# A change to a kernel

A Trainium2 kernel in raw Bass. Each change is traced through the code before it is run; then its result is given, and at the end why.

## The inputs

The reference program's inputs, by name, type and shape:

~~~text
x: float32 [50000, 128]
src: int32 [25000]
dst: int32 [25000]
edge_attr_32: float32 [25000, 32]
node_vec: float32 [50000]
L0_gnn_mW1: float32 [290, 128]
L0_gnn_mb1: float32 [128]
L0_gnn_mW2: float32 [128, 128]
L0_gnn_mb2: float32 [128]
L0_gnn_uW1: float32 [257, 128]
L0_gnn_ub1: float32 [128]
L0_gnn_uW2: float32 [128, 128]
L0_gnn_ub2: float32 [128]
L0_gnn_ln_gamma: float32 [128]
L0_gnn_ln_beta: float32 [128]
~~~

## The kernel

This version passes the check below. Parts that the changes do not touch are left out, as marked.

~~~python
from contextlib import ExitStack
import concourse.bass as bass
from concourse import mybir
P = 128
H = 128
EDGE_DIM = 32
NODES = 50000
EDGES = 25000
EPS = 1e-5
E_TILES = 4
E_STEP = E_TILES * P
EDGE_STEPS = -(-EDGES // E_STEP)
EDGES_PAD = EDGE_STEPS * E_STEP
EDGE_PAIRS = -(-EDGE_STEPS // 2)
EDGE_COLS = EDGES_PAD // P
N_TILES = 8
N_STEP = N_TILES * P
NODE_STEPS = -(-NODES // N_STEP)
NODES_PAD = NODE_STEPS * N_STEP
NODE_BLOCKS = NODE_STEPS * N_TILES
ROW = H + 1
FEAT = EDGE_DIM + 2
COORDS = 2 * E_TILES
MSG_ROW = H + 1
WINDOW = 112
SEARCH = 256
PER_LANE = 4
LANES = NODE_BLOCKS // PER_LANE
LANE_EDGES = PER_LANE * E_STEP // N_TILES
SEEN = LANE_EDGES + 2 * SEARCH
MSG_ROWS = EDGES_PAD + P
NO_NODE = NODES_PAD + N_STEP
TABLE_STEPS = -(-(NO_NODE + 1 + P) // N_STEP)
TABLE_ROWS = TABLE_STEPS * N_STEP
DUMMY = TABLE_ROWS - P
POOL_TILES = 6
RING = 4
NODE_LAG = 4
BEFORE_FLAG = 1
MAGIC = 0x5F3759DF
ROOT_SCALE, ROOT_A, ROOT_B = 0.7233932484367724, (-3.0692141, 2.756387), (-0.65370209, 0.8934843)
C_IDENT, C_LOWER = 0, P
C_BOUND = 2 * P
C_SEARCH = C_BOUND + PER_LANE + 1
C_BASE = C_SEARCH + PER_LANE + 1
C_DUMMY = C_BASE + NODE_BLOCKS
C_COLS = C_DUMMY + 1
WHOLE, EDGES_ONLY, NODES_ONLY = "whole", "edges", "nodes"
def wait(eng, semaphore, count):
    if isinstance(count, int) and count <= 0:
        return
    eng.wait_ge(semaphore, count)
def wait_apart(eng, semaphore, count, passed):
    if isinstance(count, int) and count <= 0:
        return
    eng.wait_ge(semaphore, count)
    eng.sem_inc(passed, 1)
class Step:
    def __init__(self, n, phase, quarter):
        self.n = n
        self.slot = phase % RING
        self.fills4 = quarter + phase // RING
        self.half = phase % 2
        self.fills2 = 2 * quarter + phase // 2
    def pair(self):
        return self.fills2
class Iteration:
    def __init__(self, mode, phase, quarter):
        self.mode = mode
        self.phase, self.quarter = phase, quarter
        self.n = RING * quarter + phase
        self.edges, self.nodes = mode != NODES_ONLY, mode != EDGES_ONLY
        self.lag = NODE_LAG if mode == WHOLE else RING
    def _step(self, shift, steps, present):
        n = self.n + shift
        if not present or (isinstance(n, int) and not 0 <= n < steps):
            return None
        return Step(n, self.phase + shift, self.quarter)
    def edge(self, shift):
        return self._step(shift, EDGE_STEPS, self.edges)
    def node(self, shift):
        return self._step(shift - self.lag, NODE_STEPS, self.nodes)
    def edges_upto(self, shift):
        if not self.edges:
            return EDGE_STEPS
        n = self.n + shift + 1
        return min(max(n, 0), EDGE_STEPS) if isinstance(n, int) else n
    def nodes_upto(self, shift):
        if not self.nodes:
            return 0
        n = self.n - self.lag + shift + 1
        return min(max(n, 0), NODE_STEPS) if isinstance(n, int) else n
    def begins_nodes(self):
        return isinstance(self.n, int) and self.n == (BEFORE_FLAG if self.mode == WHOLE else 0)
    def stats_before(self):
        return self.n + (EDGE_STEPS - 1 if self.mode == NODES_ONLY else 0)
PIPELINES = {WHOLE: (9, 45, NODE_STEPS + NODE_LAG + 2),
             EDGES_ONLY: (8, 44, EDGE_STEPS + 3),
             NODES_ONLY: (8, 48, NODE_STEPS + RING + 2)}
def run_pipeline(eng, mode, body, begin=0):
    first, last, total = PIPELINES[mode]
    for n in range(begin, first):
        body(Iteration(mode, n % RING, n // RING))
    with eng.Fori(first // RING, last // RING) as quarter:
        for phase in range(first % RING, first % RING + RING):
            body(Iteration(mode, phase, quarter))
    for n in range(last, total):
        body(Iteration(mode, n % RING, n // RING))
def gnn_layer(nc, rows, x_steps, ends, dst_all, dst_seen, attr, node_vec, mW1, mb1, mW2, mb2, uW1, ub1, uW2, ub2,
              gamma, beta, consts, iota_row, out):
    f32, bf16, i32 = mybir.dt.float32, mybir.dt.bfloat16, mybir.dt.int32
    ALU, ACT, AX = mybir.AluOpType, mybir.ActivationFunctionType, mybir.AxisListType
    ends_v = ends.rearrange("(s p) c -> s p c", p=P)
    attr_v = attr.rearrange("(s f) c -> s f c", f=EDGE_DIM)
    x_v = x_steps.rearrange("(s p) (j f) -> s p j f", p=P, j=N_TILES)
    out_v = out.rearrange("(s p) (j f) -> s p j f", p=P, j=N_TILES)
    coord_v = node_vec.rearrange("(s o j p) -> s o j p", o=1, j=N_TILES, p=P)
    msgs = nc.dram_tensor("msgs", (MSG_ROWS, MSG_ROW), f32, kind="Internal").ap()
    msgs_v = msgs[0:EDGES_PAD, :].rearrange("(s p t) f -> s p t f", p=P, t=E_TILES)
    first_dram = nc.dram_tensor("first_dram", (LANES, PER_LANE), i32, kind="Internal").ap()
    table = nc.dram_tensor("table", (TABLE_ROWS, H), f32, kind="Internal").ap()
# ... lines 122 to 124 left out
    with ctx:
        def sb(name, shape, dt=f32):
            return ctx.enter_context(nc.sbuf_tensor(name, shape, dt))
        def pb(name, shape, dt=f32):
            return ctx.enter_context(nc.psum_tensor(name, shape, dt))
        def sem(name):
            return ctx.enter_context(nc.semaphore(name))
# ... lines 132 to 161 left out
        msg = [sb(f"msg{b}", [P, E_TILES, MSG_ROW]) for b in range(RING)]
        x_in = [sb(f"x_in{b}", [P, N_TILES, H]) for b in range(RING)]
        x_beta = [sb(f"x_beta{b}", [P, N_TILES, H]) for b in range(RING)]
        x_norm = [sb(f"x_norm{b}", [P, N_TILES, H]) for b in range(2)]
# ... lines 166 to 170 left out
        centred = sb("centred", [P, N_TILES, H])
        y_out = [sb(f"y_out{b}", [P, N_TILES, H]) for b in range(2)]
        NS = 3 * N_TILES
        stats = sb("stats", [P, NS, 6])
# ... lines 175 to 205 left out
        msg_stored = [sem(f"msg_stored{b}") for b in range(RING)]
        x_loaded = [sem(f"x_loaded{b}") for b in range(RING)]
        coord_loaded = [sem(f"coord_loaded{b}") for b in range(2)]
        msg_loaded = [[sem(f"msg_loaded{b}{h}") for h in range(2)] for b in range(2)]
        stored = [sem(f"stored{b}") for b in range(2)]
        dst_copied, ends_norm_ready = sem("dst_copied"), sem("ends_norm_ready")
        ends_transposed, ends_copied = sem("ends_transposed"), sem("ends_copied")
        hidden_e_summed, hidden_e_ready = sem("hidden_e_summed"), sem("hidden_e_ready")
        msg_summed, msg_ready = sem("msg_summed"), sem("msg_ready")
        x_beta_low_ready, x_beta_high_ready, x_norm_ready = sem("x_beta_low_ready"), sem("x_beta_high_ready"), sem("x_norm_ready")
        x_transposed, x_copied = sem("x_transposed"), sem("x_copied")
        match_ready, iota_loaded = sem("match_ready"), sem("iota_loaded")
        hidden_n_summed, hidden_n_ready = sem("hidden_n_summed"), sem("hidden_n_ready")
        update_summed, centred_ready, out_ready = sem("update_summed"), sem("centred_ready"), sem("out_ready")
        y_mean_ready, half_out = sem("y_mean_ready"), sem("half_out")
        ends_stats, x_stats, y_stats = sem("ends_stats"), sem("x_stats"), sem("y_stats")
        stat_ops, rstd_ready = sem("stat_ops"), sem("rstd_ready")
        table_cleared, lone_loaded, lone_equal_ready = sem("table_cleared"), sem("lone_loaded"), sem("lone_equal_ready")
        lone_repeats_ready, lone_row_ready = sem("lone_repeats_ready"), sem("lone_row_ready")
        lone_summed, lone_sums_ready, lone_scattered = sem("lone_summed"), sem("lone_sums_ready"), sem("lone_scattered")
        no_messages = sem("no_messages")
        agg_loaded = [sem(f"agg_loaded{b}") for b in range(2)]
        block = ctx.enter_context(nc.Block())
        def load_flag(eng):
            eng.wait_ge(flag_known, 1)
            return eng.value_load(sorted_near[0:1, 0:1], min_val=0, max_val=1)
        N_FOLD, N_WEIGHTS, N_LATE = 6, 5, 2
        def run_steps(eng, body, scatter=None, after_first=None):
            for n in range(BEFORE_FLAG):
                body(Iteration(EDGES_ONLY, n, 0))
            if after_first:
                after_first()
            flag = load_flag(eng)
            with eng.If(flag > 0):
                run_pipeline(eng, WHOLE, body, BEFORE_FLAG)
            with eng.Else():
                run_pipeline(eng, EDGES_ONLY, body, BEFORE_FLAG)
                if scatter:
                    scatter()
                run_pipeline(eng, NODES_ONLY, body)
        @block.sync
        def _(sp):
            def load_edges(s):
                b = s.slot
                for past in (b, b + 1):
                    wait_apart(sp, gathered[past], s.fills4 * 32 * E_TILES, sp_passed)
                wait_apart(sp, dst_copied, s.n - RING + 2, sp_passed)
                sp.dma_start(end_idx[b // 2][:, :, :, :].rearrange("p s t c -> p (s t c)"), ends_v[s.pair()]).then_inc(edge_loaded[b // 2], 16)
            def load_attr(s):
                b = s.slot
                wait_apart(sp, hidden_e_summed, s.n - RING + 2, sp_passed)
                sp.dma_start(feat_t[b // 2][0:EDGE_DIM, :, :].rearrange("f s e -> f (s e)"), attr_v[s.pair()]).then_inc(attr_loaded[b // 2], 16)
            def move_coords(s):
                b = s.slot
                wait_apart(sp, coords_copied, s.n + 1, sp_passed)
                wait_apart(sp, hidden_e_summed, s.n - RING + 1, sp_passed)
                for side in range(2):
                    sp.dma_start(feat_t[b // 2][EDGE_DIM + side:EDGE_DIM + side + 1, b % 2, :].rearrange("o (t p) -> o t p", p=P),
                                 coords[b][side * E_TILES:(side + 1) * E_TILES, :]).then_inc(coords_moved[b], 16)
            def load_nodes(k):
                b = k.slot
                wait_apart(sp, x_norm_ready, k.n - RING + 1, sp_passed)
                wait_apart(sp, x_beta_low_ready, k.n - RING + 1, sp_passed)
                wait_apart(sp, x_beta_high_ready, k.n - RING + 1, sp_passed)
                sp.dma_start(x_in[b][:, :, :], x_v[k.n]).then_inc(x_loaded[b], 16)
            def store_nodes(k):
                wait_apart(sp, out_ready, k.n + 1, sp_passed)
                if isinstance(k.n, int) and k.n == NODE_STEPS - 1:
                    tail = slice(N_TILES // 2, N_TILES)
                    sp.dma_start(out_v[k.n][:, tail, :], y_out[k.half][:, tail, :]).then_inc(stored[k.half], 16)
                else:
                    sp.dma_start(out_v[k.n], y_out[k.half][:, :, :]).then_inc(stored[k.half], 16)
            def body(it):
                soon, k, done, e, own = it.node(1), it.node(0), it.node(-2), it.edge(-2), it.edge(-1)
                def load_ahead():
                    if further := it.node(5):
                        if it.begins_nodes():
                            for n in range(further.n):
                                load_nodes(Step(n, n, 0))
                        load_nodes(further)
                def load_pairs():
                    if (s := it.edge(2)) and s.slot % 2 == 0:
                        load_edges(s)
                    if (s := it.edge(0)) and s.slot % 2 == 0:
                        load_attr(s)
                def store_messages():
                    if not e:
                        return
                    wait_apart(sp, dst_copied, e.n + 1, sp_passed)
                    wait_apart(sp, msg_ready, e.n + 1, sp_passed)
                    sp.dma_start(msgs_v[e.n], msg[e.slot][:, :, :]).then_inc(msg_stored[e.slot], 16)
                def load_row():
                    if not soon:
                        return
                    wait_apart(sp, hidden_n_summed, 2 * soon.n - 2, sp_passed)
                    sp.dma_start(match[soon.half][WINDOW:WINDOW + 1, :, :], coord_v[soon.n]).then_inc(coord_loaded[soon.half], 16)
                def find_windows():
                    if not soon or it.mode != WHOLE:
                        return None
                    if isinstance(soon.n, int) and soon.n == 0:
                        sp.wait_ge(first_loaded, 16)
                        sp.wait_ge(tail_cleared, 16)
                        sp.wait_ge(msg_stored[0], 16)
                    return [sp.value_load(first_edge[0:1, bass.ds(N_TILES * soon.n + j, 1)]) for j in range(N_TILES)]
                def load_windows(firsts):
                    if not soon:
                        return
                    if it.mode == WHOLE:
                        if past := it.edge(2 - NODE_LAG):
                            wait_apart(sp, msg_stored[past.slot], 16 * (past.fills4 + 1), sp_passed)
                        for j in range(N_TILES):
                            sp.dma_start(msg_in[soon.half][0:WINDOW, j, :], msgs[bass.ds(firsts[j], WINDOW), :]).then_inc(
                                msg_loaded[soon.half][2 * j // N_TILES], 16)
                        return
                    if isinstance(soon.n, int) and soon.n == 0:
                        sp.wait_ge(lone_scattered, 16 * EDGE_COLS)
                    sp.dma_start(agg_in[soon.half][:, :, :], table_v[soon.n]).then_inc(agg_loaded[soon.half], 16)
                if not k:
                    load_ahead()
                    if own:
                        move_coords(own)
                    load_pairs()
                    firsts = find_windows()
                    store_messages()
                    load_row()
                    load_windows(firsts)
                else:
                    if own:
                        move_coords(own)
                    store_messages()
                    load_row()
                    load_windows(find_windows())
                    load_ahead()
                    load_pairs()
                if done:
                    if isinstance(done.n, int) and done.n == NODE_STEPS - 1:
                        sp.wait_ge(half_out, 1)
                        sp.dma_start(out_v[done.n][:, 0:N_TILES // 2, :], y_out[done.half][:, 0:N_TILES // 2, :]).then_inc(stored[done.half], 16)
                    store_nodes(done)
            def scatter():
                sp.wait_ge(first_loaded, 16)
                sp.wait_ge(tail_cleared, 16)
                for b in range(RING):
                    sp.wait_ge(msg_stored[b], 16 * len(range(b, EDGE_STEPS, RING)))
                with sp.Fori(0, TABLE_STEPS) as s:
                    sp.dma_start(table_clear[s], zeros[:, :, :]).then_inc(table_cleared, 16)
                with sp.Fori(0, EDGE_COLS) as i:
                    sp.wait_ge(lone_scattered, 16 * i)
                    sp.dma_start(lone_msg[:, :], msgs[bass.ds(P * i, P), :]).then_inc(lone_loaded, 16)
                    sp.dma_start(lone_own[:, :], dst_all.rearrange("(i p o) -> i p o", p=P, o=1)[i]).then_inc(lone_loaded, 16)
                    sp.dma_start(lone_dst[:, :], dst_all.rearrange("(i p) -> i p", p=P)[bass.ds(i, 1), :].broadcast_to([P, P])).then_inc(lone_loaded, 16)
            load_edges(Step(0, 0, 0))
            sp.dma_start(seen[:, :], dst_seen).then_inc(seen_loaded, 16)
            sp.dma_start(const[:, :], consts).then_inc(consts_loaded, 16)
            sp.wait_ge(zeros_made, 1)
            sp.dma_start(msgs[EDGES_PAD:MSG_ROWS, :], zeros[:, 0:2, :].rearrange("p a b -> p (a b)")[:, 0:MSG_ROW]).then_inc(tail_cleared, 16)
            sp.wait_ge(first_ready, 1)
            sp.dma_start(first_dram, first_i[:, :]).then_inc(first_stored, 16)
            sp.wait_ge(first_stored, 16)
            sp.dma_start(first_edge[:, :], first_dram.rearrange("(o a) b -> o (a b)", o=1)).then_inc(first_loaded, 16)
            run_steps(sp, body, scatter)
            for b in range(2):
                sp.wait_ge(stored[b], 16 * ((NODE_STEPS + 1 - b) // 2 + (b == (NODE_STEPS - 1) % 2)))
        @block.gpsimd
        def _(pool):
            nc.gpsimd.memset(zeros[:, :, :], 0.0).then_inc(zeros_made, 1)
            def gather(s, t, side, dst):
                nc.gpsimd.indirect_dma_start(
                    out=dst, out_offset=None, in_=rows,
                    in_offset=bass.IndirectOffsetOnAxis(ap=end_idx[s.slot // 2][:, s.slot % 2, t, side:side + 1], axis=0),
                ).then_inc(gathered[s.slot], 16)
            def body(it):
                new, later = it.edge(0), it.node(2)
                if new:
                    wait_apart(pool, edge_loaded[new.slot // 2], (new.fills4 + 1) * 16, pool_passed)
                    wait_apart(pool, ends_norm_ready, new.n - RING + 1, pool_passed)
                    wait_apart(pool, coords_turned, new.n - RING + 1, pool_passed)
                    for t in range(E_TILES):
                        gather(new, t, 0, ends_in[new.slot][:, 0, t, :])
                        gather(new, t, 1, ends_in[new.slot][:, 1, t, :])
                if later and it.node(0):
                    pool.wait_ge(x_loaded[later.slot], 16 * (later.fills4 + 1))
                    if isinstance(later.n, int) and later.n == 2:
                        pool.wait_ge(late_loaded, 16 * N_LATE)
                    wait(pool, out_ready, later.n - RING + 1)
                    if isinstance(later.n, int) and later.n == 2:
                        pool.wait_ge(x_beta_low_ready, 2)
                    else:
                        wait(pool, match_ready, 2 * later.n - 2)
                    nc.gpsimd.tensor_tensor(x_beta[later.slot][:, 0:POOL_TILES, :], x_in[later.slot][:, 0:POOL_TILES, :],
                                            beta_row[:, :, :].broadcast_to([P, POOL_TILES, H]), ALU.add).then_inc(x_beta_low_ready, 1)
            def scatter():
                pool.wait_ge(table_cleared, 16 * TABLE_STEPS)
                with pool.Fori(0, EDGE_COLS) as i:
                    wait_apart(pool, lone_row_ready, i + 1, pool_passed)
                    wait_apart(pool, lone_sums_ready, i + 1, pool_passed)
                    nc.gpsimd.indirect_dma_start(
                        out=table, out_offset=bass.IndirectOffsetOnAxis(ap=lone_row[:, 0:1], axis=0),
                        in_=lone_sums[:, :], in_offset=None, compute_op=ALU.add,
                    ).then_inc(lone_scattered, 16)
# ... lines 406 to 412 left out
        def _(pe):
            def cols(t):
                return slice(t * P, (t + 1) * P)
            pe.wait_ge(consts_loaded, 16)
            pe.wait_ge(worst_ready, 1)
# ... lines 418 to 429 left out
            def body(it):
                near, k, own, e = it.node(1), it.node(0), it.edge(-1), it.edge(-2)
                def begin_messages():
                    if not e:
                        return
                    pe.wait_ge(ends_copied, e.n + 1)
                    wait(pe, msg_ready, e.n)
                    nc.tensor.matmul(ps_e[:, :], w_src[:, :], ends_t[:, 0:E_STEP], start=True, stop=False)
                    nc.tensor.matmul(ps_e[:, :], w_dst[:, :], ends_t[:, E_STEP:], start=False, stop=False)
                    pe.wait_ge(attr_loaded[e.slot // 2], (e.fills4 + 1) * 16)
                    pe.wait_ge(coords_moved[e.slot], (e.fills4 + 1) * 32)
                    nc.tensor.matmul(ps_e[:, :], w_feat[:, :], feat_t[e.slot // 2][:, e.slot % 2, :], start=False, stop=True).then_inc(hidden_e_summed, 1)
                def turn_coords():
                    if not own:
                        return
                    pe.wait_ge(gathered[own.slot], (own.fills4 + 1) * 32 * E_TILES)
                    wait(pe, coords_copied, own.n)
                    nc.tensor.transpose(ps_f[0:COORDS, 0:P], ends_in[own.slot][:, :, :, H].rearrange("p s t -> p (s t)"), ident).then_inc(coords_turned, 1)
                def turn_nodes(edges_copied):
                    if not near:
                        return
                    pe.wait_ge(x_norm_ready, near.n + 1)
                    wait(pe, x_copied, near.n)
                    wait(pe, ends_copied, edges_copied)
                    for j in range(N_TILES):
                        last = nc.tensor.transpose(ps_t[:, cols(j)], x_norm[near.half][:, j, :], ident)
                    last.then_inc(x_transposed, 1)
                def end_messages():
                    if not e:
                        return
                    pe.wait_ge(hidden_e_ready, e.n + 1)
                    nc.tensor.matmul(ps_e[:, :], ones_bf[:, :], bias_rows[:, :, :].rearrange("p t h -> p (t h)"), start=True, stop=False)
                    for t in range(E_TILES):
                        last = nc.tensor.matmul(ps_e[:, cols(t)], hidden_e[:, cols(t)], w_fold[:, :], start=False, stop=t == E_TILES - 1)
                    last.then_inc(msg_summed, 1)
                def turn_ends(nodes_copied):
                    if not own:
                        return
                    pe.wait_ge(ends_norm_ready, own.n + 1)
                    wait(pe, ends_copied, own.n)
                    wait(pe, x_copied, nodes_copied)
                    for t in range(2 * E_TILES):
                        last = nc.tensor.transpose(ps_t[:, cols(t)], ends_norm[own.half][:, t, :], ident)
                    last.then_inc(ends_transposed, 1)
# ... lines 474 to 485 left out
                pe.wait_ge(coord_loaded[k.half], 16 * (k.fills2 + 1))
                if isinstance(k.n, int) and k.n == 0:
                    pe.wait_ge(coord_rows_loaded, 32)
                if it.mode == NODES_ONLY:
                    pe.wait_ge(agg_loaded[k.half], 16 * (k.fills2 + 1))
                for half in range(2):
                    tiles = range(half * E_TILES, (half + 1) * E_TILES)
                    bank = slice(half * E_STEP, (half + 1) * E_STEP)
                    wait(pe, hidden_n_ready, 2 * k.n - 1 + half)
                    nc.tensor.matmul(ps_hid[:, bank], w_node[:, :], h_t[k.half][:, bank], start=True, stop=False)
                    pe.wait_ge(match_ready, 2 * k.n + 1 + half)
                    for j in tiles:
                        last = nc.tensor.matmul(ps_hid[:, cols(j)], msg_in[k.half][0:WINDOW + 1, j, 0:H], match[k.half][0:WINDOW + 1, j, :],
                                                start=False, stop=j == tiles[-1] and it.mode == WHOLE)
                        if it.mode == NODES_ONLY:
                            last = nc.tensor.matmul(ps_hid[:, cols(j)], agg_in[k.half][:, j, :], ident, is_transpose=True,
                                                    start=False, stop=j == tiles[-1])
                    last.then_inc(hidden_n_summed, 1)
                turn_ends(it.nodes_upto(1))
                for half in range(2):
                    wait(pe, centred_ready, 2 * k.n - 1 + half)
                    pe.wait_ge(hidden_n_ready, 2 * k.n + 1 + half)
                    tiles = range(half * E_TILES, (half + 1) * E_TILES)
                    for j in tiles:
                        nc.tensor.matmul(ps_upd[:, cols(j)], hidden_n[:, cols(j)], w_out[:, :], start=j == tiles[0], stop=False)
                    for j in tiles:
                        last = nc.tensor.matmul(ps_upd[:, cols(j)], h_t[k.half][:, cols(j)], ident, is_transpose=True,
                                                start=False, stop=j == tiles[-1])
                    last.then_inc(update_summed, 1)
            def scatter():
                with pe.Fori(0, EDGE_COLS) as i:
                    pe.wait_ge(lone_equal_ready, i + 1)
                    pe.wait_ge(lone_sums_ready, i)
                    nc.tensor.matmul(ps_f[:, 0:P], lone_equal[:, :], lone_msg[:, 0:H], start=True, stop=True).then_inc(lone_summed, 1)
            run_steps(pe, body, scatter)
        @block.scalar
        def _(act):
            for dst, source in (
                    (w_msg[:, :], mW2), (w_agg[:, :], uW1[H:2 * H, :]), (w_node[:, :], uW1[0:H, :]),
                    (mb2_col[:, :], mb2.rearrange("(p o) -> p o", o=1)),
                    (b2_col[:, :], ub2.rearrange("(p o) -> p o", o=1)),
                    (ub1_col[:, :], ub1.rearrange("(p o) -> p o", o=1))):
                act.dma_start(dst, source).then_inc(fold_loaded, 16)
            for dst, source in (
                    (w_src[:, :], mW1[0:H, :]), (w_dst[:, :], mW1[H:2 * H, :]),
                    (w_feat[:, :], mW1[2 * H:2 * H + FEAT, :]),
                    (mb1_col[:, :], mb1.rearrange("(p o) -> p o", o=1)), (w_out[:, :], uW2)):
                act.dma_start(dst, source).then_inc(weights_loaded, 16)
            for b in range(2):
                act.dma_start(msg_in[b][WINDOW:WINDOW + 1, :, 0:H],
                              uW1[2 * H:2 * H + 1, :].rearrange("(o j) n -> o j n", j=1).broadcast_to([1, N_TILES, H])).then_inc(coord_rows_loaded, 16)
            act.wait_ge(fold_loaded, 16 * N_FOLD)
            nc.scalar.activation(spare[:, :], mb2_col[:, :], ACT.Silu)
            act.wait_ge(weights_multiplied, 1)
            nc.scalar.activation(w_msg_t[:, :], ps_t[:, 0:P], ACT.Copy).then_inc(weights_copied, 1)
            act.wait_ge(weights_multiplied, 2)
            nc.scalar.activation(w_fold[:, :], ps_hid[:, 0:P], ACT.Copy)
            nc.scalar.activation(fold_bias[:, 0, :], ps_hid[:, E_STEP:E_STEP + P], ACT.Copy).then_inc(weights_copied, 1)
            act.wait_ge(node_bias_ready, 1)
            act.wait_ge(weights_loaded, 16 * N_WEIGHTS)
            def body(it):
                later, near, k, own, e = it.node(2), it.node(1), it.node(0), it.edge(-1), it.edge(-2)
                was = (it.phase - 1) % RING
                def norm(dst, source, c, function=ACT.Identity):
                    return nc.scalar.activation(dst, source, function, bias=minus[was][:, c:c + 1], scale=rstd[was][:, c:c + 1])
                def activate_edges():
                    if not e:
                        return
                    act.wait_ge(hidden_e_summed, e.n + 1)
                    wait(act, msg_summed, e.n)
                    nc.scalar.activation(hidden_e[:, :], ps_e[:, :], ACT.Silu, bias=mb1_col[:, :]).then_inc(hidden_e_ready, 1)
                def copy_coords():
                    if not own:
                        return
                    act.wait_ge(coords_turned, own.n + 1)
                    wait(act, hidden_e_summed, own.n - RING + 1)
                    nc.scalar.activation(coords[own.slot][:, :], ps_f[0:COORDS, 0:P], ACT.Copy).then_inc(coords_copied, 1)
                def copy_nodes():
                    if not near:
                        return
                    act.wait_ge(x_transposed, near.n + 1)
                    wait(act, update_summed, 2 * near.n - 2)
                    nc.scalar.activation(h_t[near.half][:, :], ps_t[:, :], ACT.Identity, bias=b2_col[:, :]).then_inc(x_copied, 1)
                def evict_messages():
                    if not e:
                        return
                    act.wait_ge(msg_summed, e.n + 1)
                    wait(act, msg_stored[e.slot], 16 * e.fills4)
                    nc.scalar.activation(msg[e.slot][:, :, 0:H], ps_e[:, :].rearrange("p (t h) -> p t h", t=E_TILES), ACT.Copy).then_inc(msg_ready, 1)
                def norm_ends():
                    if not own:
                        return
                    act.wait_ge(edge_loaded[own.slot // 2], (own.fills4 + 1) * 16)
                    wait(act, msg_stored[own.slot], 16 * own.fills4)
                    nc.scalar.activation(msg[own.slot][:, :, H:H + 1], end_idx[own.slot // 2][:, own.slot % 2, :, 1:2], ACT.Copy).then_inc(dst_copied, 1)
                    act.wait_ge(rstd_ready, 2 * it.stats_before())
                    act.wait_ge(gathered[own.slot], (own.fills4 + 1) * 32 * E_TILES)
                    wait(act, ends_transposed, own.n - 1)
                    for t in range(E_TILES):
                        norm(ends_norm[own.half][:, t, :], ends_in[own.slot][:, 0, t, 0:H], t)
                        last = norm(ends_norm[own.half][:, E_TILES + t, :], ends_in[own.slot][:, 1, t, 0:H], E_TILES + t)
                    last.then_inc(ends_norm_ready, 1)
                def copy_ends():
                    if not own:
                        return
                    act.wait_ge(ends_transposed, own.n + 1)
                    wait(act, hidden_e_summed, own.n)
                    nc.scalar.activation(ends_t[:, :], ps_t[:, :], ACT.Relu).then_inc(ends_copied, 1)
                def norm_nodes():
                    if not later:
                        return
                    act.wait_ge(rstd_ready, 2 * it.stats_before())
                    act.wait_ge(x_loaded[later.slot], 16 * (later.fills4 + 1))
                    wait(act, x_transposed, later.n - 1)
                    for j in range(N_TILES):
                        last = norm(x_norm[later.half][:, j, :], x_in[later.slot][:, j, :], 2 * E_TILES + j, ACT.Relu)
                    last.then_inc(x_norm_ready, 1)
                if not k:
                    copy_coords()
                    activate_edges()
                    norm_ends()
                    copy_ends()
                    evict_messages()
                    copy_nodes()
                    norm_nodes()
                    return
                activate_edges()
                copy_coords()
                copy_nodes()
                evict_messages()
                norm_ends()
                for half in range(2):
                    bank = slice(half * E_STEP, (half + 1) * E_STEP)
                    act.wait_ge(hidden_n_summed, 2 * k.n + 1 + half)
                    wait(act, update_summed, 2 * k.n - 1 + half)
                    nc.scalar.activation(hidden_n[:, bank], ps_hid[:, bank], ACT.Silu, bias=node_bias[:, :]).then_inc(hidden_n_ready, 1)
                copy_ends()
                norm_nodes()
            run_steps(act, body)
        STAT_OPS = 10
        BIAS_AT = 32
        HALF = N_TILES // 2
        X_AT = 2 * E_TILES
        Y_AT = X_AT + N_TILES
        @block.vector
        def _(dve):
            V = nc.vector
            V.memset(worst[:, :], -1.0)
            V.memset(ones[:, :], 1.0).then_inc(search_ops, 1)
            dve.wait_ge(seen_loaded, 16)
            dve.wait_ge(consts_loaded, 16)
            dve.wait_ge(search_ops, 1)
            for g in range(PER_LANE + 1):
                at = g * (LANE_EDGES // PER_LANE)
                last = V.scalar_tensor_tensor(is_below[:, g, :], seen[:, at:at + 2 * SEARCH], bound[:, g:g + 1], ones[:, :],
                                              ALU.is_lt, ALU.mult, accum_out=below[:, g:g + 1])
            V.tensor_tensor(step_down[:, :], seen[:, SEARCH:SEARCH + LANE_EDGES], seen[:, SEARCH + 1:SEARCH + LANE_EDGES + 1],
                            ALU.subtract).then_inc(search_ops, 1)
            dve.wait_ge(search_ops, 2)
            V.tensor_tensor(first_f[:, :], below[:, :], search_from, ALU.add).then_inc(search_ops, 1)
            V.tensor_reduce(wrong[:, 0:1], step_down[:, :], AX.X, ALU.max)
            V.tensor_reduce(wrong[:, 1:2], below[:, :], AX.X, ALU.max)
            V.tensor_reduce(limits[:, 0:1], below[:, :], AX.X, ALU.min).then_inc(search_ops, 1)
            dve.wait_ge(search_ops, 4)
            V.tensor_copy(first_i[:, :], first_f[:, 0:PER_LANE]).then_inc(first_ready, 1)
            V.tensor_tensor(held[:, :], first_f[:, 1:PER_LANE + 1], first_f[:, 0:PER_LANE], ALU.subtract)
            V.tensor_scalar(limits[:, 1:2], wrong[:, 1:2], -float(2 * SEARCH - 1), None, ALU.add)
            V.tensor_scalar(wrong[:, 2:3], limits[:, 0:1], -1.0, 1.0, ALU.mult, ALU.add).then_inc(search_ops, 1)
            dve.wait_ge(search_ops, 5)
            V.tensor_copy(wrong[:, 1:2], limits[:, 1:2])
            V.tensor_reduce(limits[:, 2:3], held[:, :], AX.X, ALU.max).then_inc(search_ops, 1)
            dve.wait_ge(search_ops, 6)
            V.tensor_scalar(wrong[:, 3:4], limits[:, 2:3], -float(WINDOW), None, ALU.add).then_inc(search_ops, 1)
            dve.wait_ge(search_ops, 7)
            V.tensor_reduce(worst[0:LANES, :], wrong[:, :], AX.X, ALU.max).then_inc(worst_ready, 1)
            dve.wait_ge(fold_loaded, 16 * N_FOLD)
            V.tensor_copy(mb2_cols[:, :], mb2_col[:, :].broadcast_to([P, P]))
            V.tensor_copy(b2_cols[:, :], b2_col[:, :].broadcast_to([P, P])).then_inc(biases_spread, 1)
            dve.wait_ge(worst_turned, 1)
            V.tensor_reduce(worst_all[:, :], ps_t[0:1, E_STEP:E_STEP + P], AX.X, ALU.max).then_inc(search_ops, 1)
            dve.wait_ge(search_ops, 8)
            V.tensor_scalar(sorted_near[:, :], worst_all[:, :], 0.0, None, ALU.is_le).then_inc(flag_known, 1)
            dve.wait_ge(weights_multiplied, 2)
            V.tensor_tensor(node_bias[:, :], ub1_col[:, :], ps_upd[:, 0:1], ALU.subtract).then_inc(node_bias_ready, 1)
            dve.wait_ge(weights_copied, 2)
            def split_bias():
                V.memset(ones_bf[:, :], 1.0)
                V.memset(bias_rows[:, :, :], 0.0)
                V.tensor_copy(bias_part[0][:, :, :], fold_bias[:, :, :]).then_inc(bias_ops, 1)
                dve.wait_ge(bias_ops, 1)
                V.tensor_tensor(bias_rest[0][:, :, :], fold_bias[:, :, :], bias_part[0][:, :, :], ALU.subtract).then_inc(bias_ops, 1)
# ... lines 677 to 683 left out
                for part in range(3):
                    row = slice(BIAS_AT * part, BIAS_AT * part + 1)
                    last = V.tensor_copy(bias_rows[row, :, :], bias_part[part][row, :, :].broadcast_to([1, E_TILES, H]))
                last.then_inc(bias_split, 1)
            def body(it):
                new = it.edge(0)
                ahead, nxt, later, k, prev, done = it.node(4), it.node(3), it.node(2), it.node(0), it.node(-1), it.node(-2)
                b, was = it.phase % RING, (it.phase - 1) % RING
                def centre(j):
                    if not prev:
                        return
                    if j == 0:
                        dve.wait_ge(y_mean_ready, 2 * prev.n + 2)
                        wait(dve, out_ready, prev.n)
                        if isinstance(prev.n, int) and prev.n == 0:
                            dve.wait_ge(late_loaded, 16 * N_LATE)
                    last = V.scalar_tensor_tensor(centred[:, j, :], ps_upd[:, j * P:(j + 1) * P], y_mean[:, j:j + 1], gamma_row[:, 0, :],
                                                  ALU.subtract, ALU.mult)
                    if j % HALF == HALF - 1:
                        last.then_inc(centred_ready, 1)
                def match_nodes(half):
# ... lines 705 to 708 left out
                    if half == 0:
                        wait(dve, hidden_n_summed, 2 * k.n - 2)
                        if isinstance(k.n, int) and k.n == 0:
                            dve.wait_ge(iota_loaded, 16)
                    tiles = slice(half * HALF, (half + 1) * HALF)
                    V.scalar_tensor_tensor(match[k.half][0:WINDOW, tiles, :], iota[0:WINDOW, tiles, :],
                                           const[0:WINDOW, bass.ds(C_BASE + N_TILES * k.n, 1)],
                                           msg_in[k.half][0:WINDOW, tiles, H:H + 1].broadcast_to([WINDOW, HALF, P]),
                                           ALU.add, ALU.is_equal).then_inc(match_ready, 1)
                def finish(j):
                    if not done:
                        return
                    if j == 0:
                        dve.wait_ge(centred_ready, 2 * done.n + 2)
                        dve.wait_ge(rstd_ready, 2 * it.stats_before())
                        dve.wait_ge(x_beta_low_ready, done.n + 1)
                        dve.wait_ge(x_beta_high_ready, done.n + 1)
                        wait(dve, stored[done.half], 16 * done.fills2)
                    last = V.scalar_tensor_tensor(y_out[done.half][:, j, :], centred[:, j, :], rstd[was][:, Y_AT + j:Y_AT + j + 1],
                                                  x_beta[done.slot][:, j, :], ALU.mult, ALU.add)
                    if j == HALF - 1 and isinstance(done.n, int) and done.n == NODE_STEPS - 1:
                        last.then_inc(half_out, 1)
                    if j == N_TILES - 1:
                        last.then_inc(out_ready, 1)
                def add_beta():
                    if not later:
                        return
                    wait(dve, out_ready, later.n - RING + 1)
                    if isinstance(later.n, int) and later.n == 0:
                        dve.wait_ge(late_loaded, 16 * N_LATE)
                    if not k:
                        V.tensor_tensor(x_beta[later.slot][:, 0:POOL_TILES, :], x_in[later.slot][:, 0:POOL_TILES, :],
                                        beta_row[:, :, :].broadcast_to([P, POOL_TILES, H]), ALU.add).then_inc(x_beta_low_ready, 1)
                    V.tensor_tensor(x_beta[later.slot][:, POOL_TILES:, :], x_in[later.slot][:, POOL_TILES:, :],
                                    beta_row[:, :, :].broadcast_to([P, N_TILES - POOL_TILES, H]), ALU.add).then_inc(x_beta_high_ready, 1)
                def x_stat(n, j):
                    if not n:
                        return
                    if j == 0:
                        dve.wait_ge(x_loaded[n.slot], 16 * (n.fills4 + 1))
                    last = V.bn_stats(stats[:, X_AT + j, :], x_in[n.slot][:, j, :])
                    if j == N_TILES - 1:
                        last.then_inc(x_stats, 1)
                def y_stat(j):
                    if not prev:
                        return
                    if j % HALF == 0:
                        dve.wait_ge(update_summed, 2 * prev.n + 1 + j // HALF)
                    last = V.bn_stats(stats[:, Y_AT + j, :], ps_upd[:, j * P:(j + 1) * P])
                    if j == N_TILES - 1:
                        last.then_inc(y_stats, 1)
                def sum_means():
                    if not prev:
                        return
                    dve.wait_ge(y_stats, prev.n + 1)
                    V.tensor_tensor(y_sum[:, :], stats[:, Y_AT:, 1], stats[:, Y_AT:, 4], ALU.add).then_inc(y_mean_ready, 1)
                def halve_means():
                    if not prev:
                        return
                    dve.wait_ge(y_mean_ready, 2 * prev.n + 1)
                    V.tensor_scalar(y_mean[:, :], y_sum[:, :], 0.5, None, ALU.mult).then_inc(y_mean_ready, 1)
                late = prev and not new and not ahead
                def between(j):
                    if late:
                        centre(j)
                    else:
                        x_stat(ahead, j)
                if late:
# ... lines 777 to 782 left out
                    sum_means()
                else:
                    for j in range(N_TILES):
                        y_stat(j)
# ... lines 787 to 791 left out
                    for j in range(N_TILES):
                        centre(j)
                if nxt and it.begins_nodes():
                    for j in range(N_TILES):
                        x_stat(nxt, j)
# ... lines 797 to 807 left out
                base = it.stats_before() * STAT_OPS
                lo = 0 if new else X_AT if nxt else Y_AT
                hi = Y_AT + N_TILES if prev else Y_AT if nxt else X_AT
                at = slice(lo, hi)
                if new:
                    dve.wait_ge(ends_stats, new.n + 1)
# ... lines 814 to 847 left out
                wait(dve, ends_norm_ready, it.edges_upto(-RING))
                wait(dve, x_norm_ready, it.nodes_upto(-1))
                V.scalar_tensor_tensor(rstd[b][:, at], root_q[:, at], ROOT_B[1], root_r[:, at], ALU.add, ALU.mult).then_inc(rstd_ready, 1)
                dve.wait_ge(rstd_ready, 2 * it.stats_before() + 1)
                V.scalar_tensor_tensor(minus[b][:, at], s_add[:, at], -0.5, rstd[b][:, at], ALU.mult, ALU.mult).then_inc(rstd_ready, 1)
            def scatter():
                V.memset(msg_in[0][0:WINDOW, :, :], 0.0)
                V.memset(msg_in[1][0:WINDOW, :, :], 0.0).then_inc(no_messages, 1)
                with dve.Fori(0, EDGE_COLS) as i:
                    dve.wait_ge(lone_loaded, 48 * i + 48)
                    V.scalar_tensor_tensor(lone_equal[:, :], lone_dst[:, :], lone_own[:, 0:1], lower, ALU.is_equal, ALU.mult,
                                           accum_out=lone_upto[:, 0:1]).then_inc(lone_equal_ready, 1)
                    dve.wait_ge(lone_equal_ready, i + 1)
                    V.tensor_scalar(lone_repeats[:, :], lone_upto[:, :], -1.0, float(DUMMY + P), ALU.add, ALU.mult).then_inc(lone_repeats_ready, 1)
                    dve.wait_ge(lone_repeats_ready, i + 1)
                    V.scalar_tensor_tensor(lone_row[:, :], lone_repeats[:, :], dummy_row, lone_own[:, :], ALU.min, ALU.max).then_inc(lone_row_ready, 1)
                    dve.wait_ge(lone_summed, i + 1)
                    V.tensor_copy(lone_sums[:, :], ps_f[:, 0:P]).then_inc(lone_sums_ready, 1)
                dve.wait_ge(no_messages, 1)
            run_steps(dve, body, scatter, split_bias)
def kernel(x, src, dst, edge_attr_32, node_vec, L0_gnn_mW1, L0_gnn_mb1, L0_gnn_mW2, L0_gnn_mb2, L0_gnn_uW1,
# ... lines 869 to 879 left out
    x_pad[:NODES] = x
    x_steps = x_pad.reshape(NODE_STEPS, N_TILES, P, H).transpose(0, 2, 1, 3).reshape(NODE_STEPS * P, N_TILES * H)
    ends = np.full((2 * EDGE_PAIRS * E_STEP, 2), NODES, src.dtype)
    ends[:EDGES, 0] = src
# ... lines 884 to 909 left out
    args = [nc.dram_tensor(n, a.shape, mybir.dt.from_np(a.dtype), kind="ExternalInput").ap() for n, a in arrays.items()]
    out = nc.dram_tensor("out", (NODE_STEPS * P, N_TILES * H), mybir.dt.float32, kind="ExternalOutput").ap()
    gnn_layer(nc, *args, out)
    result = run_bass_kernel_spmd(nc, [arrays], core_ids=[0])
    y = result.results[0]["out"].reshape(NODE_STEPS, P, N_TILES, H).transpose(0, 2, 1, 3)
    return y.reshape(NODES_PAD, H)[:NODES]
~~~

## The check

Each version is built for the chip and then run in the instruction-level simulator with its race detector on. The run must end, and the outputs must be finite and agree with the reference within bounds. A version can fail by a data race, a semaphore race, a deadlock, NaN or inf, wrong values, a read of memory that it has not written, or a refusal by the build. The simulator fills memory that was never written with NaN and refuses most reads of bytes that still belong to an earlier tile.

## Change 1, to the kernel above

~~~diff
--- before.py
+++ after.py
@@ -268,13 +268,10 @@
                 wait_apart(sp, x_beta_low_ready, k.n - RING + 1, sp_passed)
                 wait_apart(sp, x_beta_high_ready, k.n - RING + 1, sp_passed)
                 sp.dma_start(x_in[b][:, :, :], x_v[k.n]).then_inc(x_loaded[b], 16)
-            def store_nodes(k):
+            def store_last(k):
                 wait_apart(sp, out_ready, k.n + 1, sp_passed)
-                if isinstance(k.n, int) and k.n == NODE_STEPS - 1:
-                    tail = slice(N_TILES // 2, N_TILES)
-                    sp.dma_start(out_v[k.n][:, tail, :], y_out[k.half][:, tail, :]).then_inc(stored[k.half], 16)
-                else:
-                    sp.dma_start(out_v[k.n], y_out[k.half][:, :, :]).then_inc(stored[k.half], 16)
+                tail = slice(N_TILES // 2, N_TILES)
+                sp.dma_start(out_v[k.n][:, tail, :], y_out[k.half][:, tail, :]).then_inc(stored[k.half], 16)
             def body(it):
                 soon, k, done, e, own = it.node(1), it.node(0), it.node(-2), it.edge(-2), it.edge(-1)
                 def load_ahead():
@@ -335,13 +332,11 @@
                     store_messages()
                     load_row()
                     load_windows(find_windows())
-                    load_ahead()
                     load_pairs()
-                if done:
-                    if isinstance(done.n, int) and done.n == NODE_STEPS - 1:
-                        sp.wait_ge(half_out, 1)
-                        sp.dma_start(out_v[done.n][:, 0:N_TILES // 2, :], y_out[done.half][:, 0:N_TILES // 2, :]).then_inc(stored[done.half], 16)
-                    store_nodes(done)
+                if done and not it.node(-1):
+                    sp.wait_ge(half_out, 1)
+                    sp.dma_start(out_v[done.n][:, 0:N_TILES // 2, :], y_out[done.half][:, 0:N_TILES // 2, :]).then_inc(stored[done.half], 16)
+                    store_last(done)
             def scatter():
                 sp.wait_ge(first_loaded, 16)
                 sp.wait_ge(tail_cleared, 16)
@@ -545,7 +540,20 @@
             act.wait_ge(weights_loaded, 16 * N_WEIGHTS)
             def body(it):
                 later, near, k, own, e = it.node(2), it.node(1), it.node(0), it.edge(-1), it.edge(-2)
+                further, done = it.node(5), it.node(-2)
                 was = (it.phase - 1) % RING
+                def load_nodes():
+                    if not further:
+                        return
+                    act.wait_ge(x_norm_ready, further.n - RING + 1)
+                    act.wait_ge(x_beta_low_ready, further.n - RING + 1)
+                    act.wait_ge(x_beta_high_ready, further.n - RING + 1)
+                    act.dma_start(x_in[further.slot][:, :, :], x_v[further.n]).then_inc(x_loaded[further.slot], 16)
+                def store_nodes():
+                    if not done:
+                        return
+                    act.wait_ge(out_ready, done.n + 1)
+                    act.dma_start(out_v[done.n], y_out[done.half][:, :, :]).then_inc(stored[done.half], 16)
                 def norm(dst, source, c, function=ACT.Identity):
                     return nc.scalar.activation(dst, source, function, bias=minus[was][:, c:c + 1], scale=rstd[was][:, c:c + 1])
                 def activate_edges():
@@ -619,7 +627,10 @@
                     act.wait_ge(hidden_n_summed, 2 * k.n + 1 + half)
                     wait(act, update_summed, 2 * k.n - 1 + half)
                     nc.scalar.activation(hidden_n[:, bank], ps_hid[:, bank], ACT.Silu, bias=node_bias[:, :]).then_inc(hidden_n_ready, 1)
+                    if half == 0:
+                        store_nodes()
                 copy_ends()
+                load_nodes()
                 norm_nodes()
             run_steps(act, body)
         STAT_OPS = 10
~~~

### Trace

1. The hunks, in order.
 - SP `store_nodes` becomes `store_last`. It always sends the upper half of `y_out[k.half]` and increments `stored`.
 - SP's `else` branch loses `load_ahead()`, which filled `x_in` and raised `x_loaded` while `k` exists.
 - SP's tail is now gated by `if done and not it.node(-1)`. It touches `half_out`, `y_out` and `stored`.
 - ACT gains `further`, `done`, `load_nodes` (`x_in`, `x_loaded`) and `store_nodes` (`y_out`, `stored`).
 - ACT calls `store_nodes()` after the half 0 Silu, and `load_nodes()` between `copy_ends()` and `norm_nodes()`.

2. Constants. NODES = 50000 and N_STEP = 1024 give NODE_STEPS = 49. EDGES = 25000 and E_STEP = 512 give EDGE_STEPS = 49. In WHOLE mode the lag is 4, so at iteration n: `k.n` = n-4, `done.n` = n-6, `node(-1)` = n-5, `node(5)` = n+1. PIPELINES gives first 9, last 45, total 55. The loop `Fori(2, 11)` covers phases 1 to 4, so n = 9..44, and the unrolled part ends at n = 54.

3. Are the loads of `x_in` all still issued? At n = 0 the mode is EDGES_ONLY, so `further` is None. At n = 1, `begins_nodes()` holds and `further.n` = 2, so SP loads 0, 1 and 2. At n = 2 and 3 SP loads 3 and 4, since `k` is absent. At n = 4 `k.n` = 0 and ACT loads 5. In the loop ACT loads n+1 = 10..45. At n = 47 it loads 48, and at n = 48 `further` would be 49, which is None. Steps 0..48 are each loaded once.

4. Does ACT overwrite an `x_in` slot in use? At n = 4, load 5 goes to slot 1, last holding step 1. The line `act.wait_ge(x_norm_ready, further.n - RING + 1)` asks for 2, and the waits on `x_beta_low_ready` and `x_beta_high_ready` ask for 2 also. `norm_nodes` for step 1 ran at n = 3, and `add_beta` for step 1 belongs to DVE iteration 3. The `x_stat` of step 1 sits before that add on the DVE queue, which the Trainium skill describes as strict FIFO. At a middle trip, n = 20, load 21 asks for 18, meaning steps 0..17 are finished, and slot 1 last held 17. The slot is free when the DMA is issued.

5. Could the new loads block ACT on something ACT itself must produce? `load_nodes` at n asks for counts of n-2. `x_norm_ready` reached n-1-1+1 = n-1 or more from `norm_nodes` in earlier iterations (`later.n` = n-3 at iteration n-1 gives count n-2). The beta counts of n-2 come from iteration n-1 of DVE and Pool. Pool's add for `later.n` waits on `x_loaded`, `out_ready` and `match_ready` counts from earlier work. No cycle shows here.

6. Semaphore ordering for `x_loaded`: SP raises slot 0 for steps 0 and 4, ACT for step 8 and after. Load 8 at n = 7 waits for `x_norm_ready` 5, so step 4's load has been waited for at full count and consumed. The two issuers never have increments of one slot in flight together.

7. ACT `store_nodes` mid-run, n = 20: `done.n` = 14, half 0, wait `out_ready` 15. DVE produces it in its iteration 20 through `finish`. That needs `centred_ready` 30 (DVE iteration 19), `rstd_ready` 40 (iteration 19), the betas, and `stored[0]` at 16*7. Steps 0, 2, ..., 12 give seven stores, all issued by ACT iteration 18. Part of the DVE body order is left out (787 to 791, and `match_nodes` 705 to 708). The printed waits in that region name PE work of iterations 18 and 19, `x_loaded` for step 20 (issued by ACT at n = 19), older counts of `ends_norm_ready` and `x_norm_ready`, and gathers governed by older counts. Nothing printed needs ACT's half 1 of iteration 20. The store reads `y_out` only after `out_ready`, and the rewrite waits for `stored`, so the buffer is protected.

8. Legality: ACT already issues DMAs for weights, and the Trainium skill (DMA: Bandwidth & Descriptors) lists plain transfers from SP and ACT as HWDGE. The operands are SBUF and DRAM with existing shapes.

9. Are all output stores issued? In the loop SP's `it.node(-1)` is a Step, hence truthy, so SP stores nothing and ACT stores everything. ACT's call lies after the block `if not k:` ... `norm_nodes()` `return`, so it runs only where `k` exists, n = 4..52. That yields `done.n` = 0..46.
 - n = 53: `k` would be 49, so it is None and ACT returns before `store_nodes()`. `done.n` = 47. On SP, `node(-1)` is 48, which satisfies `0 <= n < 49`, so it is a Step and `not it.node(-1)` is False. SP skips too.
 - n = 54: `done.n` = 48, `node(-1)` = 49 is None, so SP sends both halves of step 48.
 Nobody issues the store of step 47. The ACT body is printed in full, as is SP's.

10. What notices it? Step 47 has half 1. SP ends with `sp.wait_ge(stored[b], 16 * ((NODE_STEPS + 1 - b) // 2 + (b == (NODE_STEPS - 1) % 2)))`. For b = 0 that is 16*(25+1) = 416: even steps 0..46 give 24 increments of 16 and step 48 gives two, total 26, met. For b = 1 it is 16*(24+0) = 384. Odd steps 1..45 give 23 stores, so `stored[1]` stops at 368. No other line raises it, and SP waits for ever.

11. Does the other branch escape? NODES_ONLY uses lag RING = 4 and total 49+4+2 = 55, so n = 53 again has `k` None and `node(-1)` = 48. The same store is missing and the final wait is shared.

12. Could something fail earlier? DVE `finish` for step 48 waits on `stored[0]` at 16*24 = 384, met by the even stores through 46. `finish` for 47 waits on `stored[1]` at 16*23 = 368, met. `half_out` arrives at step 48. The removed `out_ready` waits on SP do not guard `msg_in` or `match`: `load_row` waits on `hidden_n_summed` 2*soon.n-2 before refilling a half. So the pipeline reaches the end, where the count is short.

13. Weighing: the missing store would also leave 1024 output rows unwritten, but the run never finishes to compare them. The hang is certain on every schedule and in both flag branches. The forecast is a deadlock at SP's final wait on `stored[1]`, 368 against 384.

Verdict before the run: it deadlocks (chance of passing: 3 in 100).

### Result

The version deadlocked.

~~~text
DeadlockException: Deadlock detected!
simulate(): machine quiescent with 5 timeline(s) still parked — deadlock:
  The program has branches, so an instruction said to be still to come may never run.
  Core 0: SP is stuck at I-11884 (UnconditionalBranch, just after kernel.py:274): stored1 (Sem152) is 368 and must be >= 384. ACT I-7571 (DMACopy, kernel.py:556) would have added 16, but ACT has gone past it and it hasn't run.
  Core 0: PE is stuck at I-11892 (EventSemaphore, just after kernel.py:507): barrier_Pool_Activation_PE_DVE_SP_release (Sem97) is 0 and must be >= 1. PL I-11899 (EventSemaphore) would add 4, but comes 1 instruction after I-11898, where PL is stuck.
  Core 0: DVE is stuck at I-11894 (EventSemaphore, just after kernel.py:738): barrier_Pool_Activation_PE_DVE_SP_release (Sem97) is 0 and must be >= 1. PL I-11899 (EventSemaphore) would add 4, but comes 1 instruction after I-11898, where PL is stuck.
  Core 0: ACT is stuck at I-11890 (EventSemaphore, just after kernel.py:629): barrier_Pool_Activation_PE_DVE_SP_release (Sem97) is 0 and must be >= 1. PL I-11899 (EventSemaphore) would add 4, but comes 1 instruction after I-11898, where PL is stuck.
  Core 0: PL is stuck at I-11898 (EventSemaphore, just after kernel.py:390): barrier_Pool_Activation_PE_DVE_SP_gather (Sem96) is 3 and must be >= 4. SP I-11895 (Drain) would add 1, but comes 1 instruction after I-11884, where SP is stuck.
~~~

## Trying a fix

Steps 9 and 10 found this fault: `stored1` at 368 instead of 384 is the missing store of node step 47. ACT I-7571 at line 556 is an already passed store of `store_nodes`. The early-return path must issue it, while SP keeps step 48.

~~~diff
--- before.py
+++ after.py
@@ -617,4 +617,6 @@
                     copy_nodes()
                     norm_nodes()
+                    if it.node(-1):
+                        store_nodes()
                     return
                 activate_edges()
~~~

At n = 53 ACT now waits for `out_ready` 48 and stores step 47, so `stored[1]` reaches 384. At n = 54 `node(-1)` is None and SP alone sends step 48; before n = 4 `done` is None. DVE needs `stored[1]` at 368 only, already met, so no cycle forms. NODES_ONLY behaves alike. The remaining risk is a fault in the moved DMAs or left-out lines that the hang hid. Chance of passing: 91 in 100.

The patched version passed the check.

The pass confirms that the early-return store closes the hang in simulation; the patched version was not run on a chip. It cures the fault and gives up nothing of the change, for ACT now stores steps 0..47 and SP only step 48. The try's "The early-return path must issue it" is too strong: SP's tail could store step 47 at n = 53. The simulator run does not show whether the NODES_ONLY path also ran.

## Why change 1 failed

The code decides this case: every store that the final count includes must be issued by some engine. Before the change, SP's tail ran under a plain `if done:`, whether or not `k` existed, so it covered every finished step. The change ties ACT's stores to `k` and SP's to a missing `it.node(-1)`, and those two conditions leave a gap. A chip would be harmed too (not run): it is an unsatisfiable semaphore wait, a cause that the Trainium skill's page on debugging hangs names.

The trace in hindsight. The forecast before the run was right. Step 9 decided it, by running n = 53 on both engines, and step 10 turned it into the counts of the final wait. Step 11 showed by the code that NODES_ONLY loses the same store.

Step 5 has one false phrase: "`x_norm_ready` reached n-1-1+1 = n-1 or more". At iteration n-1 `later.n` is n-3, so the count is n-2, as that step's own bracket says. The wait asks for exactly n-2, so its conclusion stands.

Step 7 rested partly on left-out DVE lines and said so. Its list of printed waits is wrong in the item on gathers: no printed wait of the DVE body names `gathered`; its conclusion does not rest on that item. The pass of the patched version settles its doubt, and that of step 5, for the path that the simulator took: the moved loads and stores lead to no deadlock there.

To carry over. When stores are moved from one engine to another and split by pipeline conditions, list for each of the first and last iterations which engine issues the store, early `return` included, and compare the total with the final wait.
